# A change to a kernel

A Trainium2 kernel in raw Bass. Each change is traced through the code before it is run; then its result is given, and at the end why.

## The inputs

From the reference program:

~~~python
kernel_name = 'mk_gnn_resnorm_d2_gnn_r32_7e04f8'
~~~

The reference program's inputs, by name, type and shape:

~~~text
x: float32 [3125, 128]
src: int32 [53125]
dst: int32 [53125]
edge_attr_64: float32 [53125, 64]
L0_gnn_Wq: float32 [128, 128]
L0_gnn_bq: float32 [128]
L0_gnn_Wk: float32 [128, 128]
L0_gnn_bk: float32 [128]
L0_gnn_Wv: float32 [128, 128]
L0_gnn_bv: float32 [128]
L0_gnn_Wo: float32 [128, 128]
L0_gnn_bo: float32 [128]
L0_gnn_g1: float32 [128]
L0_gnn_b1: float32 [128]
L0_gnn_g2: float32 [128]
L0_gnn_b2: float32 [128]
L0_gnn_W1: float32 [128, 512]
L0_gnn_bf1: float32 [512]
L0_gnn_W2: float32 [512, 128]
L0_gnn_bf2: float32 [128]
L1_gnn_Wq: float32 [128, 128]
L1_gnn_bq: float32 [128]
L1_gnn_Wk: float32 [128, 128]
L1_gnn_bk: float32 [128]
L1_gnn_Wv: float32 [128, 128]
L1_gnn_bv: float32 [128]
L1_gnn_We: float32 [64, 128]
L1_gnn_Wskip: float32 [128, 128]
L1_gnn_bskip: float32 [128]
L1_gnn_g1: float32 [128]
L1_gnn_b1: float32 [128]
L1_gnn_g2: float32 [128]
L1_gnn_b2: float32 [128]
L1_gnn_Wf1: float32 [128, 512]
L1_gnn_bf1: float32 [512]
L1_gnn_Wf2: float32 [512, 128]
L1_gnn_bf2: float32 [128]
~~~

## The kernel

This version passes the check below. Parts that the changes do not touch are left out, as marked.

~~~python
from contextlib import ExitStack
import concourse.bass as bass
from concourse import mybir
F32 = mybir.dt.float32
BF16 = mybir.dt.bfloat16
I32 = mybir.dt.int32
U32 = mybir.dt.uint32
U8 = mybir.dt.uint8
ACT = mybir.ActivationFunctionType
ALU = mybir.AluOpType
AX = mybir.AxisListType
ENG = mybir.EngineType
ds = bass.ds
P = 128
N = 3125
E = 53125
D = 128
H = 8
C = D // H
FF = 512
ED = 64
NB = 26
NP = NB * P
J = 16
G = 26
T = J * G
EP = T * P
CH = G * P
BW = 10 * D
BIG = 3e38
START = 32
EPS = 1e-5
SLOTS = 3
ROW = H * (J + 1)
def build(nc, a, out):
    kv_table = nc.dram_tensor("kv_table", (NP, 2 * D), F32, kind="Internal").ap()
    rel_dram = nc.dram_tensor("rel_dram", (G, J * P), BF16, kind="Internal").ap()
    block_dram = nc.dram_tensor("block_dram", (G, J), I32, kind="Internal").ap()
    gate_dram = nc.dram_tensor("gate_dram", (G, ROW), F32, kind="Internal").ap()
    same_dram = nc.dram_tensor("same_dram", (G, J), F32, kind="Internal").ap()
    with ExitStack() as ctx:
        def sb(name, shape, dt=F32):
            return ctx.enter_context(nc.sbuf_tensor(name, shape, dt))
        def sem(name):
            return ctx.enter_context(nc.semaphore(name))
        X = sb("X", [P, NP])
        Y = sb("Y", [P, NP])
        QT = sb("QT", [P, NP + P])
        AGG = sb("AGG", [P, NP + P])
        KV = sb("KV", [P, SLOTS, J, 2 * D])
        OHT = sb("OHT", [P, 2, 2, 8 * P])
        OH = sb("OH", [P, J * P])
        REL = sb("REL", [P, J * P], BF16)
        PR = sb("PR", [P, 2, 512])
        EA = sb("EA", [ED, J * P])
        SAME = sb("SAME", [P, CH + 4], U8)
        SAMER = sb("SAMER", [P, CH], U8)
        FIRST = sb("FIRST", [P, CH], U8)
        GA = sb("GA", [P, SLOTS, P + 1], BF16)
        GF = sb("GF", [P, SLOTS, P], BF16)
# ... lines 61 to 76 left out
        BIAS = sb("BIAS", [3, BW], BF16)
# ... lines 78 to 86 left out
        GB = sb("GB", [P, 4, D])
        MEAN = sb("MEAN", [P, NB])
        RS = sb("RS", [P, NB])
        SD = sb("SD", [P, NB])
        BN = sb("BN", [P, NB, 6])
        TMP = sb("TMP", [P, 768])
        Ls = sb("Ls", [P, P])
        FW = sb("FW", [P, P])
        MX = sb("MX", [P, P])
        DS = sb("DS", [P, P + 1])
        PT = sb("PT", [P, P + 1])
        PM = sb("PM", [P, P])
        SU = sb("SU", [P, P])
        ZB = sb("ZB", [P, P])
        AL = sb("AL", [P, P])
# ... lines 102 to 106 left out
        before = sb("before", [1, P])
        RCD = sb("RCD", [P, J])
        RCS = sb("RCS", [P, SLOTS, J])
        PC = sb("PC", [P, 4])
        PS = [ctx.enter_context(nc.psum_tensor(f"PS{b}", [P, 512], F32)) for b in range(8)]
# ... lines 112 to 117 left out
        pr_flat = PR[:, :, :].rearrange("p a n -> p (a n)")
        bias_raw = OH[0:3, 0:BW]
        bias_hi = pr_flat[0:3, 0:448].bitcast(BF16)
        bias_mid = pr_flat[0:3, 448:896].bitcast(BF16)
# ... lines 122 to 131 left out
        last_dst = EA[0:G, 1344:1360].bitcast(I32)
        prev_dst = EA[0:G, 1360:1376].bitcast(I32)
        same_tile = EA[0:G, 1376:1392]
        gate_rows = EA[0:G, 1392:1392 + ROW]
        count_col = EA[0:J, 1536:1536 + G]
        count_rows = PS[4][:, 0:T]
        same_rows, seen_rows, own_seen, seen_at = Y[:, 0:T], Y[:, 512:512 + T + 1], Y[:, 1024:1024 + T], Y[:, 1536:1536 + G]
        tiles = lambda x: x.rearrange("p (g e) -> p g e", g=G)
        slots = lambda x: x.rearrange("p (h j) -> p h j", h=H)
        max_row, max_col = PS[7][0:1, 0:ROW], PS[7][:, ROW:ROW + 1]
        gain_row, sum_row = PS[7][0:1, 140:140 + ROW], PS[7][0:1, 280:280 + ROW]
        sum_col, gain_at_d = PS[7][:, 420:421], PS[7][:, 424:424 + J]
        logits_t, alpha_t = PS[6][:, 0:P], PS[7][:, 0:P]
        S = {n: sem(n) for n in """x_loaded dstg_loaded dste_loaded gates_in chunks_loaded first_weights weights_loaded
            rel_stored block_loaded gate_stored row_loaded
            rel_loaded gate_loaded out_stored""".split()}
        counts = """consts_made rel_made gate_made prep_step kv_copied kv_free gates_made loops_step
            pool_go sp_go stat_step moment_step var_ready sd_ready rs_ready
            xn_ready tp_ready ht_ready proj_ready q_made x_kept
            ln_affine ln_last att_ready res_ready hidden_ready gelu_ready ffn_ready ffn_added
            shift_made out_made out2_made bias_made bias_step warmed x_summed x_shifted x_out batch_step
            oht_ready oht2_step oht2_ready qe_ready prod_done e_ready e_used l_ready lt_ready
            fwd_done bwd_done arow_ready carry_row mcol_ready col_copied shift_done d_ready exp_ready
            gain_done gain_copied weight_done sum_done total_done zrows_ready zrow_done zcol_ready zin_done z_done inv_done
            alpha_done rc_done rcd_done at_ready rce_ready rcs_ready oh_ready pv_ready agg_ready
            pc_ready act_col count_turned max_before sums_before ga_ready
            """.split()
        S.update((n, sem(n)) for n in counts)
        def values(row, at, n, engine, most):
            return nc.values_load_multi_w_load_instructions(row[0:1, ds(at, n)], engines=(engine,), min_val=0, max_val=most,
                                                               skip_runtime_bounds_check_because="they come from dst, which holds indices of nodes")[1]
        def pipelined(eng, *stages, slots=2, unroll=4):
            top = max(ahead for f, ahead in stages)
            def step(n, first, k):
                for f, ahead in stages:
                    if first is None or 0 <= first + ahead < NB:
                        f(n + ahead, (k + ahead) % slots)
            for n in range(-top, 0):
                step(n, n, n)
            trips = (NB - top) // unroll
            with eng.Fori(0, trips) as i:
                for k in range(unroll):
                    step(i * unroll + k, None, k)
            for n in range(unroll * trips, NB):
                step(n, n, n)
        def blocks(eng, f, first=0, end=NB, unroll=4):
            trips = (end - first) // unroll
            with eng.Fori(0, trips) as i:
                for k in range(unroll):
                    f(i * unroll + (first + k), (first + k) % 2)
            for n in range(first + unroll * trips, end):
                f(n, n % 2)
        def done(name, n):
            return S[name], n + START
        def rounds(f, eng):
            f(0, 0, soft=False, sums=False)
            f(1, 1, sums=False)
            with eng.Fori(0, 7) as i:
                for k in range(3):
                    f(i * 3 + (2 + k), 2 + k, i)
            f(23, 23)
            f(24, 24)
            f(25, 25, more=False)
            f(26, 26, logits=False, more=False)
            f(27, 27, logits=False, soft=False, more=False)
        kv_stored = [sem(f"kv_stored{k}") for k in range(4)]
        kv_uses = [len(range(k, NB, 4)) for k in range(4)]
        uses = [len(range(s, G, SLOTS)) for s in range(SLOTS)]
        idx_loaded = [sem(f"idx_loaded{s}") for s in range(SLOTS)]
        ea_loaded = [sem(f"ea_loaded{hh}") for hh in range(2)]
        gathered = [[sem(f"gathered{s}{hh}") for hh in range(2)] for s in range(SLOTS)]
        class Steps:
            def __init__(self, eng, name):
                self.eng, self.s, self.n = eng, S[name], 0
            def run(self, ins):
                ins.then_inc(self.s, 1)
                self.n += 1
                self.eng.wait_ge(self.s, self.n + START)
        block = ctx.enter_context(nc.Block())
        @block.sync
        def _(sp):
# ... lines 213 to 238 left out
            for l in range(2):
                def store(n, k):
                    sp.wait_ge(*done("kv_copied", n + (l * NB + 1)))
                    sp.sem_inc(S["sp_go"], 1)
                    sp.dma_start(kv_table[ds(n * P, P), :], kv_out[k]).then_inc(kv_stored[k], 16)
                def stored(n, k):
                    sp.wait_ge(kv_stored[k], n * 4 + (16 - 4 * k + 16 * kv_uses[k] * l))
                    sp.sem_inc(S["kv_free"], 1)
                def indices(n, c, i=0):
                    s, u = c % SLOTS, i + (c // SLOTS + uses[c % SLOTS] * l)
                    if l or c >= SLOTS:
                        sp.wait_ge(gathered[s][1], u * 128)
                    sp.sem_inc(S["sp_go"], 1)
                    sp.dma_start(idx[:, s, :], a["src_batch"][ds(n, 1), :, :].rearrange("a p j -> (a p) j")).then_inc(idx_loaded[s], 16)
                def places(n):
                    sp.wait_ge(*done("oht_ready", n * 2 + 2 * G * l))
                    sp.wait_ge(*done("oht2_ready", n * 2 + 2 * G * l))
                    sp.sem_inc(S["sp_go"], 1)
                    sp.dma_start(REL[:, :], rel_dram[ds(n, 1), :].broadcast_to([P, J * P])).then_inc(S["rel_loaded"], 16)
                def row_gates(n):
                    sp.wait_ge(*done("carry_row", n + G * l))
                    sp.sem_inc(S["sp_go"], 1)
                    sp.dma_start(gates[:, :], gate_dram[ds(n, 1), :]).then_inc(S["gate_loaded"], 16)
                def features(n, hh):
                    sp.wait_ge(*done("e_ready", n * 4 + (2 * hh - 2)))
                    sp.sem_inc(S["sp_go"], 1)
                    sp.dma_start(EA[:, hh * 8 * P:(hh + 1) * 8 * P], a["edge_batch"][ds(n, 1), :, hh * 8 * P:(hh + 1) * 8 * P]
                                 .rearrange("a p j -> (a p) j")).then_inc(ea_loaded[hh], 16)
                for n in range(SLOTS):
                    indices(n, n)
                places(0)
                row_gates(0)
                if l:
                    features(0, 0)
                    features(0, 1)
                pipelined(sp, (store, 2), (stored, 0), slots=4)
                places(1)
                if l == 0:
                    sp.wait_ge(*done("gates_made", 6))
                    sp.dma_start(same_rows, same_dram.rearrange("g j -> (g j)").rearrange("(a n) -> a n", a=1).broadcast_to([P, T]))                        .then_inc(S["row_loaded"], 16)
                def round(n, c, i=0):
                    if c + 3 < G:
                        indices(n + 3, c + 3, i)
                    if l and c + 1 < G:
                        features(n + 1, 0)
                    if c:
                        row_gates(n)
                    if l and c + 1 < G:
                        features(n + 1, 1)
                    if c + 2 < G:
                        places(n + 2)
                round(0, 0)
                with sp.Fori(0, 7) as i:
                    for k in range(3):
                        round(i * 3 + (1 + k), 1 + k, i)
                for n in range(22, G):
                    round(n, n)
            full = N // P
            for b0, b1 in ((0, DVE_OUT // 2), (DVE_OUT, (DVE_OUT + full) // 2), (DVE_OUT // 2, DVE_OUT), ((DVE_OUT + full) // 2, full)):
                if b1 <= DVE_OUT:
                    sp.wait_ge(*done("out_made", b1))
                else:
                    sp.wait_ge(*done("out2_made", (NB if b1 == full else b1) - DVE_OUT))
                sp.dma_start(out[b0 * P:b1 * P, :].rearrange("(b p) d -> p b d", p=P),
                             Y[:, b0 * P:b1 * P].rearrange("p (b d) -> p b d", b=b1 - b0)).then_inc(S["out_stored"], 16)
            sp.dma_start(out[full * P:N, :], Y[0:N - full * P, full * P:(full + 1) * P]).then_inc(S["out_stored"], 16)
            sp.wait_ge(S["out_stored"], 80)
        @block.gpsimd
        def _(pool):
            g = nc.gpsimd
            g.memset(ones[:, :], 1.0).then_inc(S["consts_made"], 1)
            g.memset(ones3[:, :], 1.0).then_inc(S["consts_made"], 1)
            g.memset(one_col[:, :], 1.0).then_inc(S["consts_made"], 1)
# ... lines 312 to 336 left out
            for l in range(2):
                if l:
                    def keep(n, k):
                        pool.wait_ge(*done("xn_ready", n + (2 * NB + 1)))
                        pool.sem_inc(S["pool_go"], 1)
                        g.tensor_copy(X[:, ds(n * P, P)], xn[k]).then_inc(S["x_kept"], 1)
                    blocks(pool, keep)
                for k in range(4):
                    pool.wait_ge(kv_stored[k], 16 * kv_uses[k] * (l + 1))
                def gather(n, c, i=0):
                    s, u = c % SLOTS, i + (c // SLOTS + 1 + uses[c % SLOTS] * l)
                    pool.wait_ge(idx_loaded[s], u * 16)
                    for hh in range(2):
                        pool.wait_ge(*done("agg_ready", n * 4 + (4 * G * l + 2 * hh + 2 - 4 * SLOTS)))
                        pool.sem_inc(S["pool_go"], 1)
                        for j in range(hh * 8, hh * 8 + 8):
                            g.indirect_dma_start(KV[:, s, j, :], None, kv_table,
                                                 bass.IndirectOffsetOnAxis(ap=idx[:, s, j:j + 1], axis=0)).then_inc(gathered[s][hh], 16)
                with pool.Fori(0, 8) as i:
                    for c in range(SLOTS):
# ... lines 357 to 363 left out
                    def sum_residuals(n, k):
                        pool.wait_ge(*done("res_ready", n + 1))
                        at = ds(n * P, P)
                        pool.sem_inc(S["pool_go"], 1)
                        g.tensor_tensor(X[:, at], X[:, at], Y[:, at], ALU.add).then_inc(S["x_summed"], 1)
# ... lines 369 to 383 left out
                    def scale_last(n, k):
                        pool.wait_ge(*done("xn_ready", n + (4 * NB + 1)))
                        pool.wait_ge(*done("x_out", n - 1))
                        g.tensor_tensor(hN[k], xn[k], GB[:, 2, :], ALU.mult).then_inc(S["ln_last"], 1)
                    blocks(pool, scale_last)
        @block.scalar
        def _(act):
            sc = nc.scalar
            warmed = Steps(act, "warmed")
            def warm(function):
                warmed.run(sc.activation(cols[0:1, 7:8], ones[0:1, 0:1], function))
            def roots(n):
                warm(ACT.Sqrt)
                act.wait_ge(*done("var_ready", n))
                sc.activation(SD[:, :], RS[:, :], ACT.Sqrt).then_inc(S["sd_ready"], 1)
            def w(dst, src, name="weights_loaded"):
                act.dma_start(dst, src).then_inc(S[name], 16)
# ... lines 401 to 419 left out
            for l in range(2):
                if l == 0:
                    roots(1)
                def turned(n, k):
                    act.wait_ge(*done("tp_ready", n + (2 * NB * l + 1)))
                    act.wait_ge(*done("proj_ready", n + (NB * l - 1)))
                    if l == 0:
                        sc.activation(hT[k % 2], PS[k % 2][:, 0:P], ACT.Identity, bias=gb[:, 1:2], scale=gb[:, 0:1]).then_inc(S["ht_ready"], 1)
                    else:
                        sc.activation(hT[k % 2], PS[k % 2][:, 0:P], ACT.Copy).then_inc(S["ht_ready"], 1)
                def keys_values(n, k):
                    act.wait_ge(*done("q_made", n + (NB * l + 1)))
                    act.wait_ge(*done("kv_free", n + (NB * l - 3)))
                    sc.activation(kv_out[k], PS[2 + k % 2][:, D:3 * D], ACT.Copy).then_inc(S["kv_copied"], 1)
                pipelined(act, (turned, 2), (keys_values, 0), slots=4)
                def one_hots(n):
                    act.wait_ge(S["rel_loaded"], n * 16 + (16 * G * l + 16))
                    act.wait_ge(*done("qe_ready", n * 4 + 4 * G * l))
                    for nf in range(2):
                        sc.activation(OHT[:, 1, nf, :], REL[:, 8 * P:16 * P], ACT.Abs, bias=minus_part[:, nf:nf + 1]).then_inc(S["oht2_step"], 1)
                    for nf in range(2):
                        act.wait_ge(*done("oht2_step", n * 2 + (2 * G * l + nf + 1)))
                        sc.activation(OHT[:, 1, nf, :], OHT[:, 1, nf, :], ACT.Relu, bias=one_col[:, 0:1], scale=-1.0).then_inc(S["oht2_ready"], 1)
                first = [None] * 8
                def add_up(n, c, q):
                    if q % 2 == 0:
                        first[:] = values(first_row, n * J + 4 * q, 8, ENG.Activation, N)
                    act.wait_ge(*done("agg_ready", n * 4 + (4 * G * l + q + 1)))
                    bank = PS[4 + q % 2][:, :].rearrange("p (m n) -> p m n", m=4)
                    if q == 0:
                        act.wait_ge(*done("rcs_ready", n + (G * l + 1)))
                    act.wait_ge(*done("act_col", n * (2 * J) + (2 * T * l + 8 * q)))
                    sc.activation(PC[:, :], bank[:, :, 0], ACT.Copy).then_inc(S["pc_ready"], 1)
                    for m in range(4):
                        at, j = first[q % 2 * 4 + m], 4 * q + m
                        act.wait_ge(*done("act_col", n * (2 * J) + (2 * T * l + 2 * j - 1)))
                        sc.activation(AGG[:, ds(at + 1, P - 1)], bank[:, m, 1:P], ACT.Copy).then_inc(S["act_col"], 1)
                        act.wait_ge(*done("act_col", n * (2 * J) + (2 * T * l + 2 * j)))
                        if m == 0:
                            act.wait_ge(*done("pc_ready", n * 4 + (4 * G * l + q + 1)))
                        sc.activation(AGG[:, ds(at, 1)], AGG[:, ds(at, 1)], ACT.Identity, bias=PC[:, m:m + 1],
                                      scale=RCS[:, c % SLOTS, j:j + 1]).then_inc(S["act_col"], 1)
                def exponentials(n):
                    act.wait_ge(*done("d_ready", n * 2 + (2 * G * l + 2)))
                    sc.activation(PT[:, :], DS[:, :], ACT.Exp).then_inc(S["exp_ready"], 1)
                def gates_of(n, c):
                    if l == 0 and c == 0:
                        act.wait_ge(*done("gates_made", 6))
                    sc.activation(GA[:, c % SLOTS, :], SAME[:, ds(n * P, P + 1)], ACT.Identity, bias=minus_big[:, 0:1], scale=BIG)                        .then_inc(S["ga_ready"], 1)
                    sc.activation(GF[:, c % SLOTS, :], FIRST[:, ds(n * P, P)], ACT.Identity, bias=minus_big[:, 0:1], scale=BIG)                        .then_inc(S["ga_ready"], 1)
                def round(n, c, i=0, logits=True, soft=True, sums=True, more=True):
                    if sums:
                        add_up(n - 2, c - 2, 0)
                        add_up(n - 2, c - 2, 1)
                    if soft:
                        exponentials(n - 1)
                    if logits:
                        gates_of(n, c)
                    if sums:
                        add_up(n - 2, c - 2, 2)
                        add_up(n - 2, c - 2, 3)
                    if more:
                        one_hots(n + 1)
# ... lines 483 to 490 left out
                def gelus(n, k):
                    act.wait_ge(*done("hidden_ready", n + (NB * l + 1)))
                    act.wait_ge(*done("ffn_ready", n + (NB * l - 1)))
                    for c in range(4):
                        sc.activation(gT[k][:, c, :], PS[2 + k][:, c * P:(c + 1) * P], ACT.Gelu,
                                      bias=bf1[l][:, c:c + 1]).then_inc(S["gelu_ready"], 1)
# ... lines 497 to 505 left out
            def normalise_last(n, k):
                at, one = ds(n * P, P), ds(n, 1)
                sc.activation(Y[:, at], X[:, at], ACT.Identity, bias=SD[:, one], scale=RS[:, one]).then_inc(S["out2_made"], 1)
            blocks(act, normalise_last, first=DVE_OUT)
        @block.tensor
        def _(pe):
# ... lines 512 to 517 left out
            for l in range(2):
                Wd = (3 + l) * D
                def turn(n, k):
                    pe.wait_ge(*done("xn_ready", n + (2 * NB * l + 1)))
                    pe.wait_ge(*done("ht_ready", n + (2 * NB * l - 1)))
                    te.transpose(PS[k][:, 0:P], xn[k], ident[:, :]).then_inc(S["tp_ready"], 1)
                def project(n, k):
                    pe.wait_ge(*done("ht_ready", n + (2 * NB * l + 1)))
                    pe.wait_ge(*done("kv_copied", n + (NB * l - 1)))
                    te.matmul(PS[2 + k][:, 0:Wd], ones3[:, :], Bp[l], start=True, stop=False)
                    te.matmul(PS[2 + k][:, 0:Wd], hT[k], Wp[l][:, :], start=False, stop=True).then_inc(S["proj_ready"], 1)
# ... lines 529 to 534 left out
                def queries_of(n, q):
                    if q % 2 == 0:
                        blks[:] = values(block_row, n * J + 4 * q, 8, ENG.PE, NP - P)
                        pe.wait_ge(*done("oht2_ready" if q // 2 else "oht_ready", n * 2 + (2 * G * l + 2)))
                    pe.wait_ge(*done("prod_done", n * 4 + (4 * G * l + q - 1)))
                    for m in range(4):
                        blk = blks[q % 2 * 4 + m]
                        o = PS[q % 2][:, m * P:(m + 1) * P]
                        e0 = ((4 * q + m) % 8) * P
                        te.matmul(o, OHT[:, q // 2, 0, e0:e0 + P], QT[:, ds(blk, P)], start=True, stop=False)
                        last = te.matmul(o, OHT[:, q // 2, 1, e0:e0 + P], QT[:, ds(blk + P, P)], start=False, stop=True)
                    last.then_inc(S["qe_ready"], 1)
                def edge_part(n, q):
                    if q % 2 == 0:
                        pe.wait_ge(ea_loaded[q // 2], n * 16 + 16)
                    pe.wait_ge(*done("e_used", n * 4 + (q - 1)))
                    for m in range(4):
                        e0 = (4 * q + m) * P
                        last = te.matmul(PS[2 + q % 2][:, m * P:(m + 1) * P], EA[:, e0:e0 + P], We[:, :], start=True, stop=True)
                    last.then_inc(S["e_ready"], 1)
                def turn_logits(n):
                    pe.wait_ge(*done("l_ready", n * 4 + (4 * G * l + 4)))
                    te.transpose(logits_t, Ls[:, :], ident[:, :]).then_inc(S["lt_ready"], 1)
                def maxima_row(n):
                    pe.wait_ge(*done("fwd_done", n + (G * l + 1)))
                    te.matmul(slots(max_row)[:, :, 1:J + 1], FW[:, P - 1:P], ident[:, :], start=True, stop=True)
                    te.matmul(slots(max_row)[:, :, 0], ones[0:1, 0:1], slots(mrow[:, :])[:, :, J], start=True, stop=True).then_inc(S["arow_ready"], 1)
                def maxima_col(n):
                    pe.wait_ge(*done("max_before", n + (G * l + 1)))
                    te.matmul(max_col, before[:, :], ones[0:1, 0:1], start=True, stop=True).then_inc(S["mcol_ready"], 1)
                def sums_row(n):
                    pe.wait_ge(*done("sum_done", n + (G * l + 1)))
                    te.matmul(slots(gain_row)[:, :, 1:J + 1], cols[:, 1:2], ident[:, :], start=True, stop=True)
                    te.matmul(slots(sum_row)[:, :, 0], ones[0:1, 0:1], slots(zrow[:, :])[:, :, J], start=True, stop=True)
                    te.matmul(slots(sum_row)[:, :, 1:J + 1], SU[:, P - 1:P], ident[:, :], start=True, stop=True).then_inc(S["zrows_ready"], 1)
                def sums_col(n):
                    pe.wait_ge(*done("sums_before", n + (G * l + 1)))
                    te.matmul(sum_col, before[:, :], ones[0:1, 0:1], start=True, stop=True).then_inc(S["zcol_ready"], 1)
                def turn_alpha(n):
                    pe.wait_ge(*done("alpha_done", n + (G * l + 1)))
                    te.transpose(alpha_t, AL[:, :], ident[:, :]).then_inc(S["at_ready"], 1)
                def spread_gains(n):
                    pe.wait_ge(*done("rcd_done", n + (G * l + 1)))
                    pe.wait_ge(*done("rcs_ready", n + G * l))
                    te.matmul(gain_at_d, hsel[:, :], RCD[:, :], start=True, stop=True).then_inc(S["rce_ready"], 1)
                def add_up(n, c, q):
                    if q == 0:
                        pe.wait_ge(*done("oh_ready", n * 2 + (2 * G * l + 2)))
                    pe.wait_ge(*done("pv_ready", n * 4 + (4 * G * l + q + 1)))
                    pe.wait_ge(*done("act_col", n * (2 * J) + (2 * T * l + 8 * (q - 1))))
                    for m in range(4):
                        j = 4 * q + m
                        last = te.matmul(PS[4 + q % 2][:, m * P:(m + 1) * P], KV[:, c % SLOTS, j, D:2 * D],
                                         OH[:, j * P:(j + 1) * P], start=True, stop=True)
                    last.then_inc(S["agg_ready"], 1)
                def count_at_ends():
                    pe.wait_ge(*done("loops_step", 3))
                    for g in range(G):
                        last = te.matmul(count_rows[:, g * J:(g + 1) * J], count_col[:, g:g + 1].broadcast_to([J, P]), ident[0:J, 0:J],
                                         start=True, stop=True)
                    last.then_inc(S["count_turned"], 1)
                def round(n, c, i=0, logits=True, soft=True, sums=True, more=True):
                    if sums:
                        add_up(n - 2, c - 2, 0)
                    if soft:
                        maxima_row(n - 1)
                    if sums:
                        add_up(n - 2, c - 2, 1)
                    if logits:
                        queries_of(n, 2)
                    if sums:
                        add_up(n - 2, c - 2, 2)
                    if soft:
                        maxima_col(n - 1)
                    if logits and l:
                        edge_part(n, 2)
                    if logits:
                        queries_of(n, 3)
                    if sums:
                        add_up(n - 2, c - 2, 3)
                    if logits and l:
                        edge_part(n, 3)
                    if soft:
                        sums_row(n - 1)
                        sums_col(n - 1)
                    if more:
                        queries_of(n + 1, 0)
                    if soft:
                        turn_alpha(n - 1)
                        spread_gains(n - 1)
                    if more:
                        queries_of(n + 1, 1)
                        if l:
                            edge_part(n + 1, 0)
                            edge_part(n + 1, 1)
                    if logits:
                        turn_logits(n)
# ... lines 632 to 641 left out
                for n in range(NB):
                    k = n % 2
                    pe.wait_ge(*done("res_ready", n + (NB * l - 1)))
                    if l == 0:
                        te.matmul(PS[k][:, 0:P], ones3[:, :], bo, start=True, stop=False)
                        te.matmul(PS[k][:, 0:P], AGG[:, n * P:(n + 1) * P], Wo[:, :], start=False, stop=True).then_inc(S["att_ready"], 1)
                    else:
                        te.transpose(PS[k][:, 0:P], AGG[:, n * P:(n + 1) * P], ident[:, :]).then_inc(S["att_ready"], 1)
                pe.wait_ge(*done("res_ready", NB * (l + 1)))
                def turn2(n, k):
                    if l == 0:
                        pe.wait_ge(*done("xn_ready", n + (NB + 1)))
                    else:
                        pe.wait_ge(*done("ln_affine", n * 3 + 2))
                    pe.wait_ge(*done("ht_ready", n + ((2 * l + 1) * NB - 1)))
                    te.transpose(PS[k][:, 0:P], (hN if l else xn)[k], ident[:, :]).then_inc(S["tp_ready"], 1)
                def widen(n, k):
                    pe.wait_ge(*done("ht_ready", n + ((2 * l + 1) * NB + 1)))
                    pe.wait_ge(*done("gelu_ready", n * 4 + (4 * NB * l - 4)))
                    for c in range(4):
                        last = te.matmul(PS[2 + k][:, c * P:(c + 1) * P], W1[l][:, c * P:(c + 1) * P], hT[k], start=True, stop=True)
                    last.then_inc(S["hidden_ready"], 1)
                def narrow(n, k):
                    pe.wait_ge(*done("gelu_ready", n * 4 + (4 * NB * l + 4)))
                    pe.wait_ge(*done("ffn_added", n + (NB * l - 1)))
                    o = PS[4 + k][:, 0:P]
                    te.matmul(o, ones3[:, :], bf2[l], start=True, stop=False)
                    for c in range(4):
                        last = te.matmul(o, gT[k][:, c, :], W2[l][:, c, :], start=False, stop=(c == 3))
                    last.then_inc(S["ffn_ready"], 1)
# ... lines 672 to 674 left out
        def _(dve):
            v = nc.vector
            def scan(o, gate, data, init, op0, op1):
                return v.tensor_tensor_scan(o, gate, data, init, op0, op1)
            def block_stats(src, n):
                dve.wait_ge(S["x_loaded"], 16)
                v.bn_stats(BN[:, ds(n, 1), :].rearrange("p a c -> p (a c)"), src[:, ds(n * P, P)]).then_inc(S["stat_step"], 1)
            def inv_std(n):
                dve.wait_ge(*done("stat_step", NB * n))
# ... lines 684 to 698 left out
            def normalise(o, src, n):
                return v.tensor_scalar(o, src[:, ds(n * P, P)], MEAN[:, ds(n, 1)], RS[:, ds(n, 1)], ALU.subtract, ALU.mult)
# ... lines 701 to 718 left out
            def split_biases(first, end):
                c, w = slice(first * D, end * D), (end - first) * D
                raw, parts = bias_raw[:, c], BIAS[:, c]
                hi, mid, lo, rest = bias_hi[:, 0:w], bias_mid[:, 0:w], bias_lo[:, 0:w], bias_rest[:, 0:w]
                bias.run(v.tensor_copy(hi, raw))
                bias.run(v.tensor_tensor(rest, raw, hi, ALU.subtract))
                bias.run(v.tensor_copy(mid, rest))
                bias.run(v.tensor_tensor(lo, rest, mid, ALU.subtract))
                bias.run(v.tensor_scalar(parts, hi, ident[0:3, 0:1], None, ALU.mult))
                bias.run(v.scalar_tensor_tensor(parts, mid, ident[0:3, 1:2], parts, ALU.mult, ALU.add))
                bias.run(v.scalar_tensor_tensor(parts, lo, ident[0:3, 2:3], parts, ALU.mult, ALU.add))
                dve.sem_inc(S["bias_made"], 1)
# ... lines 731 to 735 left out
            for l in range(2):
                def normal(n, k):
                    dve.wait_ge(*done("tp_ready", n + (2 * NB * l - 1)))
                    if l:
                        dve.wait_ge(*done("x_kept", n - 1))
                    normalise(xn[k], X, n).then_inc(S["xn_ready"], 1)
                def queries(n, k):
                    at = ds(n * P, P)
                    dve.wait_ge(*done("proj_ready", n + (NB * l + 1)))
                    if l:
                        dve.wait_ge(*done("x_kept", n + 1))
                        v.tensor_tensor(Y[:, at], PS[2 + k][:, 3 * D:4 * D], X[:, at], ALU.add).then_inc(S["batch_step"], 1)
                    v.tensor_scalar(QT[:, at], PS[2 + k][:, 0:D], 0.25, None, ALU.mult).then_inc(S["q_made"], 1)
                def one_hots1(n):
                    dve.wait_ge(S["rel_loaded"], n * 16 + (16 * G * l + 16))
                    dve.wait_ge(*done("qe_ready", n * 4 + (4 * G * l - 2)))
                    for nf in range(2):
                        yield v.tensor_scalar(OHT[:, 0, nf, :], REL[:, 0:8 * P], iota_part[:, nf:nf + 1], None,
                                              ALU.is_equal).then_inc(S["oht_ready"], 1)
                def add_edges(n, c, i, q):
                    s, u = c % SLOTS, i + (c // SLOTS + 1 + uses[c % SLOTS] * l)
                    if q % 2 == 0:
                        dve.wait_ge(gathered[s][q // 2], u * 128)
                    if l:
                        dve.wait_ge(*done("e_ready", n * 4 + (q + 1)))
                        kv = KV[:, s, 4 * q:4 * q + 4, :].rearrange("p j (t d) -> p j t d", t=2)
                        ep = PS[2 + q % 2][:, :].rearrange("p (j d) -> p j d", j=4).unsqueeze(2).broadcast_to([P, 4, 2, D])
                        v.tensor_tensor(kv, kv, ep, ALU.add).then_inc(S["e_used"], 1)
                def products(n, c, q):
                    if l:
                        dve.wait_ge(*done("e_used", n * 4 + (q + 1)))
                    dve.wait_ge(*done("qe_ready", n * 4 + (4 * G * l + q + 1)))
                    dve.wait_ge(*done("l_ready", n * 4 + (4 * G * l + q - 1)))
                    v.tensor_tensor(PR[:, q % 2, :].rearrange("p (j d) -> p j d", j=4), KV[:, c % SLOTS, 4 * q:4 * q + 4, 0:D],
                                    PS[q % 2][:, :].rearrange("p (j d) -> p j d", j=4), ALU.mult).then_inc(S["prod_done"], 1)
                def add_products(n, q):
                    dve.wait_ge(*done("prod_done", n * 4 + (4 * G * l + q + 1)))
                    if q == 0:
                        dve.wait_ge(*done("lt_ready", n + G * l))
                    v.tensor_reduce(Ls[:, :].rearrange("p (h j) -> p j h", h=H)[:, 4 * q:4 * q + 4, :],
                                    PR[:, q % 2, :].rearrange("p (j h c) -> p j h c", j=4, h=H), AX.X, ALU.add).then_inc(S["l_ready"], 1)
                of = lambda x, n: x[:, ds(n * P, P)]
                def forward_max(n, c):
                    dve.wait_ge(*done("lt_ready", n + (G * l + 1)))
                    dve.wait_ge(*done("ga_ready", n * 2 + (2 * G * l + 2)))
                    scan(FW[:, :], GA[:, c % SLOTS, 0:P], logits_t, -BIG, ALU.add, ALU.max).then_inc(S["fwd_done"], 1)
                def backward_max(n, c):
                    dve.wait_ge(*done("fwd_done", n + (G * l + 1)))
                    scan(MX[:, ::-1], GA[:, c % SLOTS, 1:P + 1][:, ::-1], FW[:, ::-1], -BIG, ALU.add, ALU.max).then_inc(S["bwd_done"], 1)
                def carry_max(n):
                    dve.wait_ge(S["gate_loaded"], n * 16 + (16 * G * l + 16))
                    dve.wait_ge(*done("arow_ready", n + (G * l + 1)))
                    scan(mrow[:, :], gates[:, :], max_row, 0.0, ALU.add, ALU.max).then_inc(S["carry_row"], 1)
                    dve.wait_ge(*done("carry_row", n + (G * l + 1)))
                    v.tensor_copy(before[:, :].rearrange("p (h j) -> p h j", h=H), slots(mrow[:, :])[:, :, 0:J]).then_inc(S["max_before"], 1)
                def copy_col(n):
                    dve.wait_ge(*done("mcol_ready", n + (G * l + 1)))
                    v.tensor_copy(cols[:, 0:1], max_col).then_inc(S["col_copied"], 1)
                def shifts(n, c):
                    dve.wait_ge(*done("col_copied", n + (G * l + 1)))
                    dve.wait_ge(*done("bwd_done", n + (G * l + 1)))
                    v.scalar_tensor_tensor(MX[:, :], GF[:, c % SLOTS, :], cols[:, 0:1], MX[:, :], ALU.add, ALU.max).then_inc(S["shift_done"], 1)
                    dve.wait_ge(*done("shift_done", n + (G * l + 1)))
                    v.tensor_tensor(DS[:, 0:P], logits_t, MX[:, :], ALU.subtract).then_inc(S["d_ready"], 1)
                    v.tensor_scalar(DS[:, P:P + 1], cols[:, 0:1], MX[:, 0:1], 0.0, ALU.subtract, ALU.min).then_inc(S["d_ready"], 1)
                p_of = PT if l else PM
                def segment_sums(n):
                    dve.wait_ge(*done("exp_ready", n + (G * l + 1)))
                    if l == 0:
                        v.scalar_tensor_tensor(PM[:, :], of(LOOP1, n), 1.0, PT[:, 0:P], ALU.add, ALU.mult).then_inc(S["weight_done"], 1)
                    v.tensor_tensor(cols[:, 1:2], PT[:, P:P + 1], FIRST[:, ds(n * P + (P - 1), 1)], ALU.mult).then_inc(S["gain_done"], 1)
                    if l == 0:
                        dve.wait_ge(*done("weight_done", n + 1))
                    scan(SU[:, :], of(SAME, n), p_of[:, 0:P], 0.0, ALU.mult, ALU.add).then_inc(S["sum_done"], 1)
                def totals(n):
                    dve.wait_ge(*done("sum_done", n + (G * l + 1)))
                    scan(ZB[:, ::-1], of(SAMER, n), SU[:, ::-1], 0.0, ALU.mult, ALU.max).then_inc(S["total_done"], 1)
                def carry_sum(n):
                    dve.wait_ge(*done("zrows_ready", n + (G * l + 1)))
                    v.tensor_copy(grow[:, :], gain_row).then_inc(S["gain_copied"], 1)
                    dve.wait_ge(*done("gain_copied", n + (G * l + 1)))
                    scan(zrow[:, :], grow[:, :], sum_row, 0.0, ALU.mult, ALU.add).then_inc(S["zrow_done"], 1)
                    dve.wait_ge(*done("zrow_done", n + (G * l + 1)))
                    v.tensor_copy(before[:, :].rearrange("p (h j) -> p h j", h=H), slots(zrow[:, :])[:, :, 0:J]).then_inc(S["sums_before"], 1)
                def sum_before(n):
                    dve.wait_ge(*done("zcol_ready", n + (G * l + 1)))
                    v.tensor_tensor(cols[:, 2:3], sum_col, PT[:, P:P + 1], ALU.mult).then_inc(S["zin_done"], 1)
                    dve.wait_ge(*done("zin_done", n + (G * l + 1)))
                    dve.wait_ge(*done("total_done", n + (G * l + 1)))
                    v.scalar_tensor_tensor(ZB[:, :], of(FIRST, n), cols[:, 2:3], ZB[:, :], ALU.mult, ALU.add).then_inc(S["z_done"], 1)
                    dve.wait_ge(*done("z_done", n + (G * l + 1)))
                    v.reciprocal(ZB[:, :], ZB[:, :]).then_inc(S["inv_done"], 1)
                    dve.wait_ge(*done("inv_done", n + (G * l + 1)))
                    v.tensor_tensor(AL[:, :], p_of[:, 0:P], ZB[:, :], ALU.mult).then_inc(S["alpha_done"], 1)
                    v.scalar_tensor_tensor(cols[:, 3:4], FIRST[:, ds(n * P, 1)], cols[:, 2:3], ZB[:, 0:1], ALU.mult, ALU.mult).then_inc(S["rc_done"], 1)
                def gains(n):
                    dve.wait_ge(*done("rc_done", n + (G * l + 1)))
                    dve.wait_ge(*done("rce_ready", n + G * l))
                    v.tensor_scalar(RCD[:, :], dsel[:, :], cols[:, 3:4], None, ALU.mult).then_inc(S["rcd_done"], 1)
                def windows(n, hh):
                    if hh == 0:
                        dve.wait_ge(*done("agg_ready", n * 4 + 4 * G * l))
                    v.tensor_tensor(OH[:, hh * 8 * P:(hh + 1) * 8 * P].rearrange("p (m n) -> p m n", m=8),
                                    iota_row[:, :].unsqueeze(1).broadcast_to([P, 8, P]),
                                    rel_edge[:, ds(n * J + 8 * hh, 8)].unsqueeze(2).broadcast_to([P, 8, P]),
                                    ALU.is_equal).then_inc(S["oh_ready"], 1)
                def scale_at_d(n, c):
                    dve.wait_ge(*done("rce_ready", n + (G * l + 1)))
                    dve.wait_ge(*done("act_col", n * (2 * J) + (2 * T * l - 2 * J)))
                    v.tensor_copy(RCS[:, c % SLOTS, :], gain_at_d).then_inc(S["rcs_ready"], 1)
                def weigh(n, c, q):
                    if q == 0:
                        dve.wait_ge(*done("at_ready", n + (G * l + 1)))
                    v4 = KV[:, c % SLOTS, 4 * q:4 * q + 4, D:2 * D].rearrange("p m (h c) -> p m h c", h=H)
                    at = alpha_t.rearrange("p (h j) -> p j h", h=H)[:, 4 * q:4 * q + 4, :].unsqueeze(3).broadcast_to([P, 4, H, C])
                    v.tensor_tensor(v4, v4, at, ALU.mult).then_inc(S["pv_ready"], 1)
                def round(n, c, i=0, logits=True, soft=True, sums=True, more=True):
                    if logits:
                        add_edges(n, c, i, 0)
                    if soft:
                        forward_max(n - 1, c - 1)
                    if logits:
                        products(n, c, 0)
                    if soft:
                        backward_max(n - 1, c - 1)
                    if logits:
                        add_edges(n, c, i, 1)
                        add_products(n, 0)
                        products(n, c, 1)
                    if soft:
                        carry_max(n - 1)
                    if logits:
                        add_products(n, 1)
                    places = one_hots1(n + 1) if more else iter(())
                    if soft:
                        copy_col(n - 1)
                    next(places, None)
                    if soft:
                        shifts(n - 1, c - 1)
                    if logits:
                        add_edges(n, c, i, 2)
                        products(n, c, 2)
                    next(places, None)
                    if logits:
                        add_products(n, 2)
                    if soft:
                        segment_sums(n - 1)
                        totals(n - 1)
                    if logits:
                        add_edges(n, c, i, 3)
                        products(n, c, 3)
                    if soft:
                        windows(n - 1, 0)
                        carry_sum(n - 1)
                        windows(n - 1, 1)
                        sum_before(n - 1)
                        gains(n - 1)
                    if logits:
                        add_products(n, 3)
                    if soft:
                        scale_at_d(n - 1, c - 1)
                        for q in range(4):
                            weigh(n - 1, c - 1, q)
                    if l == 0 and c == 0:
                        first_loops()
                def count_loops():
                    dve.wait_ge(S["chunks_loaded"], 16 * 2 * H)
                    here, same = dstB[:, :, 1:P + 1], tiles(SAME[:, 0:CH])[:, :, 1:P]
                    v.tensor_tensor(same, dstB[:, :, 2:P + 1], dstB[:, :, 1:P], ALU.is_equal).then_inc(S["gates_made"], 1)
                    v.tensor_tensor(tiles(LOOP1[:, :]), here, srcB, ALU.is_equal).then_inc(S["gates_made"], 1)
                    v.tensor_tensor(tiles(FIRST[:, :]), here, dstB[:, :, 0:1].broadcast_to([P, G, P]), ALU.is_equal).then_inc(S["gates_made"], 1)
                    dve.wait_ge(*done("gates_made", 6))
                    v.tensor_copy(tiles(SAMER[:, :])[:, :, 1:P], same[:, :, ::-1]).then_inc(S["loops_step"], 1)
                    scan(count, SAME[:, 0:CH], LOOP1[:, :], 0.0, ALU.mult, ALU.add).then_inc(S["loops_step"], 1)
                    dve.wait_ge(*done("loops_step", 2))
                    v.tensor_copy(count_col, tiles(count)[0:J, :, P - 1]).then_inc(S["loops_step"], 1)
                    v.scalar_tensor_tensor(LOOP1[:, :], count, 1.0, LOOP1[:, :], ALU.is_equal, ALU.mult).then_inc(S["loops_step"], 1)
                def loops_before():
                    dve.wait_ge(S["row_loaded"], 16)
                    dve.wait_ge(*done("count_turned", 1))
                    v.memset(seen_rows[:, 0:1], 0.0).then_inc(S["loops_step"], 1)
                    scan(seen_rows[:, 1:T + 1], same_rows, count_rows, 0.0, ALU.mult, ALU.add).then_inc(S["loops_step"], 1)
                    dve.wait_ge(*done("loops_step", 6))
                    by_batch = lambda x: x.rearrange("p (g j) -> p g j", g=G)
                    v.tensor_tensor(by_batch(own_seen), by_batch(seen_rows[:, 0:T]), dsel[:, :].unsqueeze(1).broadcast_to([P, G, J]), ALU.mult)                        .then_inc(S["loops_step"], 1)
                    dve.wait_ge(*done("loops_step", 7))
                    v.tensor_reduce(seen_at, by_batch(own_seen), AX.X, ALU.add).then_inc(S["loops_step"], 1)
                def first_loops():
                    v.memset(AGG[:, :], 0.0).then_inc(S["gates_made"], 1)
                    dve.wait_ge(*done("loops_step", 8))
                    v.tensor_tensor(tiles(count), tiles(FIRST[:, :]), seen_at.unsqueeze(2).broadcast_to([P, G, P]), ALU.mult).then_inc(S["loops_step"], 1)
                    dve.wait_ge(*done("loops_step", 9))
                    v.tensor_tensor(LOOP1[:, :], LOOP1[:, :], count, ALU.is_gt).then_inc(S["loops_step"], 1)
                    dve.wait_ge(*done("loops_step", 10))
# ... lines 930 to 942 left out
                def residual(n, k):
                    at = ds(n * P, P)
                    dve.wait_ge(*done("att_ready", n + (NB * l + 1)))
                    v.tensor_tensor(Y[:, at], PS[k][:, 0:P], (Y if l else X)[:, at], ALU.add).then_inc(S["res_ready"], 1)
                def residual_stats(n, k):
                    dve.wait_ge(*done("res_ready", n + (NB * l + 1)))
                    block_stats(Y, n)
                pipelined(dve, (residual, 1), (residual_stats, 0))
                inv_std(2 if l == 0 else 4)
                def normal2(n, k):
                    if l == 0:
                        dve.wait_ge(*done("tp_ready", n + (NB - 1)))
                        normalise(xn[k], Y, n).then_inc(S["xn_ready"], 1)
                    else:
                        normalise(Y[:, ds(n * P, P)], Y, n).then_inc(S["xn_ready"], 1)
                def turned2(n, k):
                    dve.wait_ge(*done("tp_ready", n + ((2 * l + 1) * NB + 1)))
                    dve.wait_ge(*done("hidden_ready", n + (NB * l - 1)))
                    if l == 0:
                        v.tensor_scalar(hT[k], PS[k][:, 0:P], gb[:, 2:3], gb[:, 3:4], ALU.mult, ALU.add).then_inc(S["ht_ready"], 1)
                    else:
                        v.tensor_copy(hT[k], PS[k][:, 0:P]).then_inc(S["ht_ready"], 1)
                def add_ffn(n, k):
                    at = ds(n * P, P)
                    dve.wait_ge(*done("ffn_ready", n + (NB * l + 1)))
                    if l == 0:
                        dve.wait_ge(*done("x_summed", n + 1))
                        v.tensor_tensor(X[:, at], PS[4 + k][:, 0:P], X[:, at], ALU.add).then_inc(S["ffn_added"], 1)
                    else:
                        dve.wait_ge(*done("ln_affine", n * 3 + 3))
                        v.tensor_tensor(Y[:, at], PS[4 + k][:, 0:P], Y[:, at], ALU.add).then_inc(S["ffn_added"], 1)
                def ffn_stats(n, k):
                    dve.wait_ge(*done("ffn_added", n + (NB * l + 1)))
                    block_stats(Y if l else X, n)
# ... lines 977 to 979 left out
            def normal3(n, k):
                dve.wait_ge(*done("ln_last", n - 1))
                normalise(xn[k], Y, n).then_inc(S["xn_ready"], 1)
            def add_input(n, k):
                at = ds(n * P, P)
                dve.wait_ge(*done("ln_last", n + 1))
                v.tensor_tensor(X[:, at], X[:, at], hN[k], ALU.add).then_inc(S["x_out"], 1)
            def out_stats(n, k):
                dve.wait_ge(*done("x_out", n + 1))
                block_stats(X, n)
            pipelined(dve, (normal3, 3), (add_input, 1), (out_stats, 0))
            inv_std(6)
            v.scalar_tensor_tensor(SD[:, :], MEAN[:, :], -1.0, RS[:, :], ALU.mult, ALU.mult).then_inc(S["shift_made"], 1)
            blocks(dve, lambda n, k: normalise(Y[:, ds(n * P, P)], X, n).then_inc(S["out_made"], 1), end=DVE_OUT)
DVE_OUT = 14
FIRST_WEIGHTS = 17
WEIGHTS = 22
_SHAPED = ["L0_gnn_Wq", "L0_gnn_bq", "L0_gnn_Wk", "L0_gnn_bk", "L0_gnn_Wv", "L0_gnn_bv", "L0_gnn_Wo", "L0_gnn_bo",
# ... lines 998 to 1001 left out
def kernel(**inputs):
# ... lines 1003 to 1029 left out
    for name, v in arrays.items():
        dt = U32 if name == "src_batch" else mybir.dt.from_np(v.dtype)
        a[name] = nc.dram_tensor(f"in_{name}", v.shape, dt, kind="ExternalInput").ap()
    out = nc.dram_tensor("out_0", (N, D), F32, kind="ExternalOutput").ap()
# ... lines 1034 to 1037 left out
~~~

## The check

Each version is built for the chip and then run in the instruction-level simulator with its race detector on. The run must end, and the outputs must be finite and agree with the reference within bounds. A version can fail by a data race, a semaphore race, a deadlock, NaN or inf, wrong values, a read of memory that it has not written, or a refusal by the build. The simulator fills memory that was never written with NaN and refuses most reads of bytes that still belong to an earlier tile.

## Change 1, to the kernel above

~~~diff
--- before.py
+++ after.py
@@ -36,6 +36,7 @@
     kv_table = nc.dram_tensor("kv_table", (NP, 2 * D), F32, kind="Internal").ap()
     rel_dram = nc.dram_tensor("rel_dram", (G, J * P), BF16, kind="Internal").ap()
     block_dram = nc.dram_tensor("block_dram", (G, J), I32, kind="Internal").ap()
+    window_dram = nc.dram_tensor("window_dram", (G, P, J * P), F32, kind="Internal").ap()
     gate_dram = nc.dram_tensor("gate_dram", (G, ROW), F32, kind="Internal").ap()
     same_dram = nc.dram_tensor("same_dram", (G, J), F32, kind="Internal").ap()
     with ExitStack() as ctx:
@@ -144,7 +145,7 @@
         logits_t, alpha_t = PS[6][:, 0:P], PS[7][:, 0:P]
         S = {n: sem(n) for n in """x_loaded dstg_loaded dste_loaded gates_in chunks_loaded first_weights weights_loaded
             rel_stored block_loaded gate_stored row_loaded
-            rel_loaded gate_loaded out_stored""".split()}
+            rel_loaded gate_loaded windows_stored windows_loaded out_stored""".split()}
         counts = """consts_made rel_made gate_made prep_step kv_copied kv_free gates_made loops_step
             pool_go sp_go stat_step moment_step var_ready sd_ready rs_ready
             xn_ready tp_ready ht_ready proj_ready q_made x_kept
@@ -259,6 +260,16 @@
                     sp.wait_ge(*done("carry_row", n + G * l))
                     sp.sem_inc(S["sp_go"], 1)
                     sp.dma_start(gates[:, :], gate_dram[ds(n, 1), :]).then_inc(S["gate_loaded"], 16)
+                def windows(n):
+                    there = window_dram[ds(n, 1), :, :].rearrange("a p n -> (a p) n")
+                    if l == 0:
+                        sp.wait_ge(*done("oh_ready", n * 2 + 2))
+                        sp.sem_inc(S["sp_go"], 1)
+                        sp.dma_start(there, OH[:, :]).then_inc(S["windows_stored"], 16)
+                    else:
+                        sp.wait_ge(*done("agg_ready", n * 4 + 4 * G))
+                        sp.sem_inc(S["sp_go"], 1)
+                        sp.dma_start(OH[:, :], there).then_inc(S["windows_loaded"], 16)
                 def features(n, hh):
                     sp.wait_ge(*done("e_ready", n * 4 + (2 * hh - 2)))
                     sp.sem_inc(S["sp_go"], 1)
@@ -271,6 +282,8 @@
                 if l:
                     features(0, 0)
                     features(0, 1)
+                    sp.wait_ge(S["windows_stored"], 16 * G)
+                    windows(0)
                 pipelined(sp, (store, 2), (stored, 0), slots=4)
                 places(1)
                 if l == 0:
@@ -287,12 +300,15 @@
                         features(n + 1, 1)
                     if c + 2 < G:
                         places(n + 2)
+                    if c > l:
+                        windows(n - 1)
                 round(0, 0)
                 with sp.Fori(0, 7) as i:
                     for k in range(3):
                         round(i * 3 + (1 + k), 1 + k, i)
                 for n in range(22, G):
                     round(n, n)
+                windows(G - 1)
             full = N // P
             for b0, b1 in ((0, DVE_OUT // 2), (DVE_OUT, (DVE_OUT + full) // 2), (DVE_OUT // 2, DVE_OUT), ((DVE_OUT + full) // 2, full)):
                 if b1 <= DVE_OUT:
@@ -578,8 +594,10 @@
                     pe.wait_ge(*done("rcs_ready", n + G * l))
                     te.matmul(gain_at_d, hsel[:, :], RCD[:, :], start=True, stop=True).then_inc(S["rce_ready"], 1)
                 def add_up(n, c, q):
-                    if q == 0:
-                        pe.wait_ge(*done("oh_ready", n * 2 + (2 * G * l + 2)))
+                    if q == 0 and l == 0:
+                        pe.wait_ge(*done("oh_ready", n * 2 + 2))
+                    if q == 0 and l:
+                        pe.wait_ge(S["windows_loaded"], n * 16 + 16)
                     pe.wait_ge(*done("pv_ready", n * 4 + (4 * G * l + q + 1)))
                     pe.wait_ge(*done("act_col", n * (2 * J) + (2 * T * l + 8 * (q - 1))))
                     for m in range(4):
@@ -832,9 +850,11 @@
                     dve.wait_ge(*done("rc_done", n + (G * l + 1)))
                     dve.wait_ge(*done("rce_ready", n + G * l))
                     v.tensor_scalar(RCD[:, :], dsel[:, :], cols[:, 3:4], None, ALU.mult).then_inc(S["rcd_done"], 1)
-                def windows(n, hh):
+                def windows(n, c, hh):
                     if hh == 0:
-                        dve.wait_ge(*done("agg_ready", n * 4 + 4 * G * l))
+                        dve.wait_ge(*done("agg_ready", n * 4))
+                    if hh == 0 and c:
+                        dve.wait_ge(S["windows_stored"], n * 16)
                     v.tensor_tensor(OH[:, hh * 8 * P:(hh + 1) * 8 * P].rearrange("p (m n) -> p m n", m=8),
                                     iota_row[:, :].unsqueeze(1).broadcast_to([P, 8, P]),
                                     rel_edge[:, ds(n * J + 8 * hh, 8)].unsqueeze(2).broadcast_to([P, 8, P]),
@@ -884,10 +904,13 @@
                     if logits:
                         add_edges(n, c, i, 3)
                         products(n, c, 3)
-                    if soft:
-                        windows(n - 1, 0)
+                    if soft and l == 0:
+                        windows(n - 1, c - 1, 0)
+                    if soft:
                         carry_sum(n - 1)
-                        windows(n - 1, 1)
+                    if soft and l == 0:
+                        windows(n - 1, c - 1, 1)
+                    if soft:
                         sum_before(n - 1)
                         gains(n - 1)
                     if logits:
~~~

### Trace

1. The diff, hunk by hunk.
 - `window_dram` is added: (26, 128, 2048) F32, Internal DRAM, 1 MiB per batch.
 - Semaphores `windows_stored` and `windows_loaded` are added; they lie outside `counts`.
 - SP gets `windows(n)`: in layer 0 it stores `OH` to DRAM, in layer 1 it loads `OH` back.
 - SP, before the layer-1 `pipelined`: `sp.wait_ge(S["windows_stored"], 16 * G)` and `windows(0)`.
 - SP `round`: `if c > l: windows(n - 1)`; after the rounds, `windows(G - 1)`.
 - PE `add_up`, q == 0: `oh_ready` in layer 0, `windows_loaded` at `n * 16 + 16` in layer 1.
 - DVE `windows(n, c, hh)` waits on `agg_ready` and, when c is nonzero, `windows_stored`.
 - DVE `round` makes windows only when l == 0.

2. Shapes and legality. `there` rearranges one batch to (128, 2048), which matches `OH` [P, J * P] in F32. SP issues a plain SBUF to DRAM copy with no cast. The 128 partitions are dim 0, each row is contiguous at 8 KiB, and the increment is 16. SBUF does not grow. The semaphore list gains two names, and the printed names total under the 256 on the core, of which some are reserved. This closes.

3. START offset. `done` adds 32 only for names raised to that base. Both new semaphores are waited on with raw values, as `gate_loaded` is, and count from 0: `windows_stored` reaches 16 after one store and `windows_loaded` reaches 16 after one load. The constants fit.

4. Layer 0: does the DVE overwrite `OH` while the store reads it? For batch n, DVE waits `windows_stored` at n * 16.
 - Batch 0 (c = 0) needs no store. Batch 1 waits 16, the store of batch 0. Batch 25 waits 400.
 - The `c` passed is `c - 1`. Python calls of `rounds` give c = 1 at n = 1, then c = 2, 3, 4 in the loop, then 23 and up. So `c - 1` is zero only for batch 0, and a folded c does no harm here.
 - `agg_ready` at n * 4 covers the PE reads of batch n - 1.
 Half 1 follows half 0 on the same engine, behind the same waits. Closed by `dve.wait_ge(S["windows_stored"], n * 16)`.

5. Can increments of two stores mix? Store n is issued after `oh_ready` 2n + 2, and those windows were made only after `windows_stored` reached 16n. One store is in flight at a time, so the partial increments the Trainium skill describes for DMA semaphores cannot fill another store's count.

6. Layer 0: does SP's new wait block something that DVE needs? SP round n ends with `windows(n - 1)`, which waits for DVE round n to make windows n - 1.
 - DVE round n needs rel rows from `places(n + 1)`, issued in SP round n - 1, and the gates of batch n - 1 from `row_gates(n - 1)`, also SP round n - 1.
 - `windows(n - 1)` on DVE needs the store of batch n - 2, from SP round n - 1.
 - PE `add_up(n - 2)`, in PE round n, needs `oh_ready` of that batch, already made.
 No cycle appears at n = 1, 12 or 25. The layer-0 SP loop has c = 1, 2, 3 and every one exceeds 0, so rounds 1 to 25 store batches 0 to 24 and the trailing call stores 25: 26 stores, 416 in all. That matches `16 * G`.

7. Layer-1 start. SP waits for 416, then `windows(0)` waits `agg_ready` at 104 plus START. Layer 0 makes 26 * 4 = 104 of these, so PE has finished with `OH`. The stores have landed before DRAM is read, so the DMA read after write is ordered by a full completion count. Nothing DVE does in layer 1 writes windows.

8. Layer 1, loads by round. The calls are `round(0, 0)`, then in the Fori `round(i * 3 + (1 + k), 1 + k, i)` for k = 0, 1, 2, then n = 22 to 25. Question: is `c` the true batch number? In the Fori it is a Python constant 1, 2 or 3 on every trip. `if c > l` is decided while the body is traced, with l = 1:
 - k = 0, c = 1: false, so no load is emitted in that body position on any trip.
 - k = 1, c = 2: load of batch n - 1.
 - k = 2, c = 3: load of batch n - 1.
 Trip i = 0: n = 1 emits none (batch 0 was loaded already), n = 2 loads batch 1, n = 3 loads batch 2. Trip i = 1: n = 4 emits none, so batch 3 is never loaded; n = 5 loads 4, n = 6 loads 5. Middle trip i = 3: n = 10 skips batch 9. Trip i = 6: n = 19 skips batch 18. The tail, c = 22 to 25, loads 21 to 24, and the last call loads 25. Batches 3, 6, 9, 12, 15 and 18 are missing: 20 loads instead of 26.

9. Effect on waits. After batches 0, 1 and 2 `windows_loaded` is 48. PE reaches `add_up(3, ..., 0)` in its round 5 and waits `n * 16 + 16` = 64. The only source of the next 16 is SP's `windows(4)` in SP round 5. That first runs `sp.wait_ge(*done("agg_ready", n * 4 + 4 * G))` with n = 4: 16 + 104 = 120. PE has completed batches 0 to 2 of layer 1, so `agg_ready` stands at 104 + 12 = 116 over START. It needs the four increments of batch 3, which sit behind PE's wait for 64. PE waits for SP, SP waits for PE, and no other engine increments either semaphore.

10. Could a stale load let PE through instead? `windows_loaded` has one incrementer, SP's layer-1 branch, and every load there is gated by `agg_ready`. Load 1 needs 108 and load 2 needs 112, which PE supplies; load 4 needs 120. Timing cannot change this.

11. Is there an earlier race in layer 1? Load n starts only after PE has finished batch n - 1, and PE reads only after the full count, so batches 0 to 2 are clean. Lines left out may use `OH` around the biases; nothing is guessed.

12. Weighing. Layer 0 and the first three batches of layer 1 are ordered. The compile-time `c` in the folded SP loop drops the load of batch 3, and the cycle in step 9 follows on every schedule before wrong windows could be read. The forecast is a hang in layer 1, with PE at `windows_loaded` 64 and SP at `agg_ready` 120 plus START.

Verdict before the run: it deadlocks (chance of passing: 2 in 100).

### Result

The version deadlocked.

~~~text
DeadlockException: Deadlock detected!
simulate(): machine quiescent with 9 timeline(s) still parked — deadlock:
  Core 0: PE waits for SP, SP waits for DVE, DVE waits for PE.
  The program has branches, so an instruction said to be still to come may never run.
  Core 0: PE is stuck at I-17624 (FusedRegOps, just before kernel.py:605): windows_loaded (Sem114) is 48 and must be >= 64. SP I-666 (DMACopy, kernel.py:272) adds 16 on each pass of its loop, and SP is stuck in that loop at I-631; 6 more instructions would add to it.
  Core 0: SP is stuck at I-631 (EventSemaphore, just before kernel.py:262): carry_row (Sem167) is 62 and must be >= 63. DVE I-15144 (TensorScalarPtr, kernel.py:696) adds 1 on each pass of its loop, and DVE is stuck in that loop at I-15144; 6 more instructions would add to it.
  Core 0: DVE is stuck at I-15144 (TensorScalarPtr, kernel.py:696): arow_ready (Sem166) is 62 and must be >= 63. PE I-11025 (Matmult, kernel.py:577) adds 1 on each pass of its loop, and PE is stuck in that loop at I-17624; 6 more instructions would add to it.
  Core 0: PL is stuck at I-1284 (EventSemaphore, just before kernel.py:369): agg_ready (Sem192) is 148 and must be >= 150. PE I-11020 (Matmult, kernel.py:605) adds 1 on each pass of its loop, and PE is stuck in that l
~~~

## Trying a fix

Steps 8 and 9 found this: `if c > l:` drops the load of batch 3, so PE waits for `windows_loaded` 64 at 48. SP stops earlier than forecast, at `carry_row` 62 of 63, through DVE. Every round from 1 must load; `windows(0)` moves into round 1.

~~~diff
--- before.py
+++ after.py
@@ -284,5 +284,4 @@
                     features(0, 1)
                     sp.wait_ge(S["windows_stored"], 16 * G)
-                    windows(0)
                 pipelined(sp, (store, 2), (stored, 0), slots=4)
                 places(1)
@@ -301,5 +300,5 @@
                     if c + 2 < G:
                         places(n + 2)
-                    if c > l:
+                    if c:
                         windows(n - 1)
                 round(0, 0)
~~~

Rounds 1 to 25 now load batches 0 to 24 and the trailing call loads 25: 26 loads, 416 in all. Load n - 1 needs only batch n - 2 summed, which PE does in round n, before PE round n + 1 needs the load. SP still waits for 416 stored. The risk is batches past 3 of layer 1, never run so far, where DVE no longer waits for `agg_ready`, and left-out uses of `OH`. The printed waits cover the first. Chance of passing: 90 in 100.

The patched version passed the check.

The run confirms all 26 loads of layer 1 and the waits left there; the patched version was not run on a chip. It cures the fault and keeps the reload from DRAM, but gives up batch 0's load ahead of the layer-1 `pipelined`. "Every round from 1 must load" is too strong: a `round(1, 1)` called before the `Fori`, with the loop bounds moved to suit, could skip its load and keep the early `windows(0)` (not run). "Batches past 3 of layer 1, never run so far" is inexact: batch 3 had not been summed either, while batch 4 had already had its forward maxima made.

## Why change 1 failed

A Python test is decided while the loop body is built, so it holds for a traced position on every trip; this rule comes from the code. Before the change, DVE made the windows in both layers with no test on c, and PE waited on `oh_ready` for each batch. The unmet waits are in the program itself, so a chip would hang too (not run).

The trace in hindsight. The forecast of a deadlock was right. Step 8 decided it, and a recount agrees with its 20 loads. Step 9 has the right stuck PE wait, and `windows(4)` does begin with the `agg_ready` wait, but the step misses that SP parks before it, in `row_gates(5)`. Its "SP waits for PE" holds only through DVE. Step 12 is therefore false in "SP at `agg_ready` 120 plus START". The 116 over START is confirmed by the message's 148. Step 11 leaves the use of `OH` in left-out lines open; the patched version's run settles that in the simulator only for that version, whose load of batch 0 comes later. For the early load the failed run reported no race before it stopped.

To carry over. When a guard on a Python slot number is added inside a folded loop, list which batches each traced position serves on every trip and compare the number of increments with the consumer's per-batch wait. Then walk the producer's round from its top to name the wait where it really parks.
